# A change to a kernel

A Trainium2 kernel in raw Bass. Each change is traced through the code before it is run; then its result is given, and at the end why.

## The inputs

From the reference program:

~~~python
kernel_name = 'mk_gnn_resnorm_d1_gnn_r8_7ff9af'
~~~

The reference program's inputs, by name, type and shape:

~~~text
x: float32 [1250, 768]
src: int32 [40000]
dst: int32 [40000]
edge_type_3: int32 [40000]
L0_gnn_W1: float32 [3, 768, 768]
L0_gnn_q1: float32 [768, 4]
L0_gnn_k1: float32 [768, 4]
L0_gnn_b1: float32 [768]
L0_gnn_W2: float32 [3, 768, 768]
L0_gnn_q2: float32 [768, 1]
L0_gnn_k2: float32 [768, 1]
L0_gnn_b2: float32 [768]
~~~

## The kernel

This version passes the check below. Parts that the changes do not touch are left out, as marked.

~~~python
import itertools
from contextlib import ExitStack
import concourse.bass as bass
from concourse import mybir
P = 128
F32 = mybir.dt.float32
F32R = mybir.dt.float32r
BF16 = mybir.dt.bfloat16
I32 = mybir.dt.int32
U32 = mybir.dt.uint32
U16 = mybir.dt.uint16
ALU = mybir.AluOpType
# ... lines 13 to 15 left out
Z_EPS = 1e-16
# ... lines 17 to 22 left out
def rgat(nc, x, src, dst, etype, W1, q1, k1, b1, W2, q2, k2, b2, out):
    N, F = x.shape
# ... lines 25 to 28 left out
    KT = F // P
    NT = (N + P - 1) // P
    NP = NT * P
    U1 = 2 * R * NT
    TAIL = N - (NT - 1) * P
    RS = R * NT
# ... lines 35 to 37 left out
    HC = F // 2 + QC2
    HF = F // 2
    EP = 80
    EC = E // EP
    NW = NP // WIN
    SW = NW // 2
    WM = RS * WIN
    RUNL = RUN * P
    PADL = RUNL
# ... lines 47 to 58 stand in the diff
    assert EP * EC == E and R == 3 and H == 4 and WM * 2 <= 512 and NW <= 2 * P and HD * 2 == HF
    UNITS = [(b, t) for t0 in (0, DT) for b in range(2) for t in range(t0, t0 + DT)] + [(b, t) for b in range(2, 2 * R) for t in range(NT)]
    NU = len(UNITS)
    FIRSTU = [min(u for u, (b, t) in enumerate(UNITS) if b == b_) for b_ in range(2 * R)]
    LASTU = [max(u for u, (b, t) in enumerate(UNITS) if b == b_) for b_ in range(2 * R)]
    QKB = 3
# ... lines 65 to 71 stand in the diff
        def sb(name, shape, dt=F32):
            return ctx.enter_context(nc.sbuf_tensor(name, shape, dt))
        def sem(name):
# ... lines 75 to 83 stand in the diff
        b1b, b2b = bb[:, 0:F], bb[:, F:2 * F]
        zm = sb("zm", [P, 512], BF16)
        NMISC = max(2 * F, WM // 2 + P // 2 + KT * 2 * H + NT * (QC + R * H) + NT * R * H + 4 * NT * H + NT * QC)
        misc_at = nc.sbuf_base
        misc = sb("misc", [P, NMISC])
# ... lines 89 to 95 stand in the diff
            assert at[0] <= NMISC
            return misc[:, at[0] - n:at[0]]
        i_m = early(WM // 2).bitcast(BF16)
        i_s = early(P // 2).bitcast(BF16)
        qv1 = early(KT * 2 * H).rearrange("p (k h) -> p k h", k=KT)
# ... lines 101 to 105 left out
        qk2t = sb("qk2t", [P, NT, QC2])
# ... lines 107 to 112 left out
        ps = [ctx.enter_context(nc.psum_tensor(f"ps{i}", [P, 512], F32)) for i in range(8)]
        def cut(at, n):
            assert at + n <= ARENA, (at, n)
            return ar[:, at:at + n]
        WS = KT * F
        wslot = [cut(i * WS, WS).rearrange("p (k f) -> p k f", k=KT) for i in range(2)]
        pos = [2 * WS]
        def take(n):
            pos[0] += n
            return cut(pos[0] - n, n)
# ... lines 123 to 147 left out
        pos[0] = 2 * WS
# ... lines 149 to 154 left out
        pos[0] = 0
        NX = 5
# ... lines 157 to 159 left out
        e1_at = pos[0]
        e1 = [take(2 * DH).rearrange("p (h d) -> p h d", h=2) for _ in range(5)]
        e1 = [e1[-1]] + e1[:-1]
        assert e1_at + 4 * 2 * DH >= 2 * WS and e1_at <= WS
        hst = take(DT * HF).rearrange("p (t f) -> p t f", t=DT)
        hmn = take(DT * HF).rearrange("p (t f) -> p t f", t=DT)
        abr_at = pos[0]
        abr = take(R * 4 * DH).rearrange("p (r c d) -> p r c d", r=R, c=4)
        def take_r(name, n):
            pos[0] += -pos[0] % 8
            take(n)
# ... lines 171 to 177 stand in the diff
        NRAW, KR = 4, 2
        def fp32r(name, at, n):
            assert at + n <= ARENA
            return nc.alloc_sbuf_tensor_at(name, [P, n], F32R, offset=arena_at + at * 4)
        w2_raw = [cut(at, n).rearrange("p (k f) -> p k f", k=KT) for at, n in ((AT_A0, WS2[0]), (AT_A1, WS2[1]))]
        w2_lo = [fp32r(f"w2_lo{i}", at, n)[:, :].rearrange("p (k f) -> p k f", k=KT) for i, (at, n) in enumerate(((AT_A0, WS2[0]), (AT_A1, WS2[1])))]
        w2_hi = [fp32r(f"w2_hi{i}", at, n)[:, :].rearrange("p (k f) -> p k f", k=KT) for i, (at, n) in enumerate(((AT_B0, WS2[0]), (AT_B1, WS2[1])))]
        xt_hi = fp32r("xt_hi", AT_HI, NT * F)[:, :].rearrange("p (t k s) -> p t k s", t=NT, k=KT)
        xt_lo = nc.alloc_sbuf_tensor_at("xt_lo", [P, NT * F], F32R, offset=xT_at)[:, :].rearrange("p (t k s) -> p t k s", t=NT, k=KT)
        stg2 = [fp32r("stg2_0", AT_STG, F), nc.alloc_sbuf_tensor_at("stg2_1", [P, F], F32R, offset=b1b_at),
                nc.alloc_sbuf_tensor_at("stg2_2", [P, F], F32R, offset=misc_at)]
        stg2 = [s[:, :].rearrange("p (a f) -> p a f", a=2) for s in stg2]
        NSTG = len(stg2)
        raw2 = [cut(AT_RAW + i * KR * HF, KR * HF).rearrange("p (k f) -> p k f", k=KR) for i in range(NRAW)]
        qrow = [cut(AT_ROW, F), cut(AT_RAW + NRAW * KR * HF, F)]
        assert AT_RAW + NRAW * KR * HF + F <= AT_W
        Mk2 = cut(AT_RAW, R * NP).rearrange("p (h d) -> p h d", h=R)
        cneg2 = [misc[:, F:F + NP // 2].bitcast(BF16), cut(AT_ROW, NP // 2).bitcast(BF16), b2b[:, 0:NP // 2].bitcast(BF16)]
        NM2 = len(cneg2)
        w2p = misc[:, F + NP // 2:F + NP // 2 + 3 * KT * QC2].rearrange("p (b k c) -> p b k c", b=3, k=KT)
        assert AT_RAW + R * NP <= AT_W
        NG = 3
# ... lines 200 to 248 stand in the diff
        xr_in = [sem(f"xr_in{i}") for i in range(NX)]
        ab_in = [sem(f"ab_in{i}") for i in range(R)]
        xres_in = [sem(f"xres_in{i}") for i in range(NXR)]
        w2_in = [sem(f"w2_in{i}") for i in range(2)]
        raw_in = [sem(f"raw_in{i}") for i in range(NRAW)]
        x2_out = [sem(f"x2_out{i}") for i in range(NSTG)]
        x2_in = [sem(f"x2_in{i}") for i in range(NX2)]
# ... lines 256 to 269 left out
        CPH = KT // KR
        NDOT = 2 * R * CPH
        DOT_AT = {7 + (7 * c) // 6: c for c in range(NDOT)}
        COL_AT = max(DOT_AT) + 1
        QK_AT = FIRSTU[QKB]
# ... lines 275 to 282 stand in the diff
        RING = NX
        PAIRS = NW // 2
        PRE = 4
        WT_AT = {(i - PRE) * 7 // 3: i for i in range(PRE, R * KT)}
        WQ_AT = {p + 2: i for p, i in WT_AT.items()}
# ... lines 288 to 304 left out
        def bank1(g, i):
            return ps[(DT * g + i) % 8]
        def ht_banks(g):
            return bank1(g + 1, DT), bank1(g + 1, DT + 1)
        NB1 = 4
        def unit1_bank(u):
            return ps[2 + u % NB1]
        def wt_bank(i):
# ... lines 313 to 326 stand in the diff
            return w_in[n % 2], 16 * (n // 2 + 1)
        def used(n):
            if n < R:
                return S["wq_done"], (n + 1) * KT
            return S["t_done"], (n - R + 1) * 2 * NT
        block = ctx.enter_context(nc.Block())
        @block.sync
        def _(sp):
            for t, a in ((dsti, dst), (srci, src), (eti, etype)):
                sp.dma_start(t[0:EP, :], a.rearrange("(p c) -> p c", p=EP)).then_inc(S["edges_in"], 16)
            sp.dma_start(qv1[:, :, 0:H], q1.rearrange("(k p) h -> p k h", p=P), allow_slow_non_contiguous=True).then_inc(S["qv_in"], 16)
            sp.dma_start(qv1[:, :, H:2 * H], k1.rearrange("(k p) h -> p k h", p=P), allow_slow_non_contiguous=True).then_inc(S["qv_in"], 16)
            sp.wait_ge(S["code_ready"], 1)
            sp.dma_start(code_d[0:E].rearrange("(p c) -> p c", p=EP), code[0:EP, :]).then_inc(S["code_out"], 16)
            sp.dma_start(code_d[E:E + PADL].rearrange("(a c) -> a c", a=1), f1[0:1, 0:PADL]).then_inc(S["code_out"], 16)
            sp.wait_ge(S["x_zero"], 1)
            sp.dma_start(x_sb[:, 0:XG, :], x[0:XG * P, :].rearrange("(t p) f -> p t f", p=P)).then_inc(S["x_in"], 16)
# ... lines 344 to 349 left out
            def load_w2(b):
                if b >= 2:
                    sp.wait_ge(S["t_done"], U1 + LASTU[b - 2] + 1)
                w = W2[b // 2].rearrange("(k p) f -> p k f", p=P)[:, :, (b % 2) * HF:(b % 2 + 1) * HF]
                sp.dma_start(w2_raw[b % 2][:, :, 0:HF], w).then_inc(w2_in[b % 2], 16)
            def load_raw(c):
                r, b, k0 = c // (2 * CPH), c // CPH % 2, c % CPH * KR
                if c >= NRAW:
                    sp.wait_ge(S["dot"], 2 * KR * (c - NRAW + 1))
# ... lines 359 to 362 left out
            sp.dma_start(w_b0[:, :, 0:HF], W1[0].rearrange("(k p) f -> p k f", p=P)[:, :, 0:HF]).then_inc(S["b0_in"], 16)
# ... lines 364 to 373 left out
            for u, (b, t) in enumerate(UNITS1):
                if u == AB1_AT:
# ... lines 376 to 380 left out
                    sp.wait_ge(S["t_done"], 4 * NT)
                    for i in range(NX):
                        sp.dma_start(xring[i], xr_d[i, 0]).then_inc(xr_in[i], 16)
                sp.wait_ge(S["t_evac"], u + 1)
                sp.dma_start(xr_d[b // 2 * NT + t, b % 2], stg1[u % NS1]).then_inc(xr_out[u % NS1], 16)
                if u == 2 * NT - 1:
                    load_w(5)
# ... lines 388 to 393 stand in the diff
                    with sp.Fori(0 if g or r else 1, NT // NX) as j:
                        for i in range(NX):
                            sp.wait_ge(S["a_used"], j * NX + ((g * R + r) * NT + i + 1))
                            sp.dma_start(xring[i], xr_d[bass.ds(j * NX + (r * NT + i), 1), hp].squeeze(0)).then_inc(xr_in[i], 16)
                    sp.wait_ge(S["e_ready"], (g * R + r + 1) * NT)
                    if g + 1 < NG1:
                        load_ab1(g + 1, r)
                    elif r == 0:
                        load_w2(0)
                    elif r == R - 1:
                        load_w2(1)
            def load_ab2(g, r):
                d0, d1 = PARTS[g]
                sp.dma_start(ab2r[:, r, :, 0:d1 - d0], ab2_d[r * 2:r * 2 + 2, d0:d1].partition_broadcast(P)).then_inc(ab_in[r], 16)
# ... lines 408 to 414 stand in the diff
                else:
                    q = next(q for q in range(s - 1, -1, -1) if x2_slot(q)[0] == i)
                    sp.wait_ge(S["a_used"], RING + NST + q + 1)
# ... lines 418 to 423 stand in the diff
            for u, (b, t) in enumerate(UNITS):
                if u == AB2_AT:
                    ab_store(L2)
                    for r in range(R):
                        load_ab2(0, r)
                sp.wait_ge(S["t_evac"], U1 + u + 1)
                n = b // 2 * NT + t
                sp.dma_start(xr2_d[n][:, :, b % 2 * HF:(b % 2 + 1) * HF], stg2[u % NSTG].bitcast(F32)).then_inc(x2_out[u % NSTG], 16)
                if u == 6:
                    sp.wait_ge(S["h_tr"], 3 * NG1)
                    sp.dma_start(qrow[1], k2.rearrange("f h -> h f").broadcast_to([P, F])).then_inc(S["row_in"], 16)
                    for c in range(NRAW):
                        load_raw(c)
                for b_ in range(2, 2 * R):
                    if u == LASTU[b_ - 2]:
# ... lines 439 to 477 stand in the diff
            pool.wait_ge(S["pool_ready"], 1)
            io = dict(allow_small_or_imprecise_dtypes=True)
            nc.gpsimd.affine_select(out=ident[:, :], in_=ident[:, :], compare_op=ALU.not_equal, fill=1.0,
                                    base=0, pattern=[[-1, P]], channel_multiplier=1).then_inc(S["consts"], 1)
            nc.gpsimd.iota(wrow, [[1, NW]], base=0, channel_multiplier=0, **io).then_inc(S["consts"], 1)
            nc.gpsimd.iota(small[:, 0:2], [[SW, 2]], base=0, channel_multiplier=1, **io).then_inc(S["consts"], 1)
            nc.gpsimd.memset(onesf[:, :], 1.0).then_inc(S["consts"], 1)
            nc.gpsimd.iota(wid, [[SW, 2], [0, RUN], [1, SW]], base=0, channel_multiplier=0, **io).then_inc(S["consts"], 1)
            nc.gpsimd.iota(i_m[:, :], [[1, WM]], base=0, channel_multiplier=0, **io).then_inc(S["consts"], 1)
            nc.gpsimd.iota(i_s[:, :], [[1, P]], base=0, channel_multiplier=0, **io).then_inc(S["consts"], 1)
            nc.gpsimd.memset(zm[:, :], 0.0).then_inc(S["consts"], 1)
            pool.wait_ge(S["code_out"], 32)
            pool.wait_ge(S["row_ready"], 1)
            for s in range(2):
                nc.gpsimd.indirect_dma_start(rowb[0:SW, s, :], None, code_d[0:E].rearrange("(p c) -> p c", c=EC),
                                             bass.IndirectOffsetOnAxis(smalli[0:SW, s:s + 1], 0)).then_inc(S["rows_in"], 16)
# ... lines 494 to 501 left out
        def _(act):
            copy = ACT.Copy
            n = 0
            for t0 in range(0, NT, XG):
                for kt in range(KT):
                    w = min(XG, NT - t0) * P
                    act.wait_ge(S["x_tr"], n + 1)
                    nc.scalar.activation(xT[:, kt, t0 * P:t0 * P + w], ps[n % 2][:, 0:w], copy).then_inc(S["xt_ready"], 1)
                    n += 1
            def wq_out(i):
# ... lines 512 to 514 left out
                nc.scalar.activation(o, ps[6 + i % 2][:, 0:2 * H].rearrange("p (a h) -> p a h", a=2), copy).then_inc(S["wq_ready"], 1)
# ... lines 516 to 522 left out
            def transform_out(u):
# ... lines 524 to 526 left out
                act.wait_ge(S["t_done"], u + 1)
# ... lines 528 to 531 left out
                if b == 0:
                    nc.scalar.activation(qk1t[:, t, :], v[:, HF:HF + QC], copy)
                    nc.scalar.activation(ks1[:, t, :], v[:, HF + QC // 2:HF + QC], copy, scale=SLOPE).then_inc(S["qk_ready"], 1)
                nc.scalar.activation(o, v[:, 0:HF].rearrange("p (h c) -> p h c", h=2), copy).then_inc(S["t_evac"], 1)
            def mask1(i):
                if i == 0:
                    act.wait_ge(S["ct_final"], 1)
                    act.wait_ge(S["t_done"], NT)
                if i >= NCN:
                    act.wait_ge(S["mk_step"], (i - NCN + 1) * H)
                nc.scalar.activation(cneg[i % NCN], Ct[:, i, :], copy, bias=-BIG, scale=2 * BIG).then_inc(S["mk_cneg"], 1)
# ... lines 543 to 546 left out
            act.sem_inc(S["c_ready"], 2)
# ... lines 548 to 573 left out
            def ht_out(g, c):
# ... lines 575 to 578 left out
                nc.scalar.activation(xTt[:, dh * DT + 4, hp * 3 + c, :], b[:, 0:P], copy, bias=-1.0).then_inc(S["ht_ready"], 1)
# ... lines 580 to 582 left out
            for g in range(NG1):
                hp, dh = group1(g)
                for r in range(R):
                    act.wait_ge(ab_in[r], 16 * (g + 1))
                    for t in range(NT):
                        if g == 0 and r == 0 and t == 1:
                            act.wait_ge(S["t_done"], U1)
                        step = g * RS + r * NT + t
                        act.wait_ge(S["a_used"], step + 1)
# ... lines 592 to 601 left out
            def w2_upper(b, i):
                act.wait_ge(w2_in[b % 2], 16 * (b // 2 + 1))
                if b >= 2:
                    act.wait_ge(S["t_done"], U1 + LASTU[b - 2] + 1)
                if b == 1:
                    act.wait_ge(S["a_used"], RING + NST)
                nc.scalar.activation(w2_hi[b % 2][:, 3 * i:3 * i + 3, 0:HF], w2_raw[b % 2][:, 3 * i:3 * i + 3, 0:HF], copy).then_inc(S["w2_hi_ready"], 1)
            def xt_upper(t):
                lo, hi = t * F, (t + 1) * F - 1
                last_x = 5 if hi >= e2_at else hi // XB + 1
                if lo < e2_at:
                    act.wait_ge(S["a_used"], RING + NST - 5 + last_x)
                if hi >= e2_at and lo < e1_at:
                    act.wait_ge(S["e2_free"], NST + 2)
                if hi >= e1_at:
                    act.wait_ge(S["a_used"], RING + NST - 5 + min(5, (hi - e1_at) // (2 * DH) + 2))
                if t >= DT:
                    act.wait_ge(S["ht_ready"], 3 * NG1)
                nc.scalar.activation(xt_hi[:, t], xTt[:, t], copy).then_inc(S["xt_hi_ready"], 1)
            def unit_out(u):
                b, t = UNITS[u]
                act.wait_ge(S["t_done"], U1 + u + 1)
                if b == QKB:
                    nc.scalar.activation(qk2t[:, t, :], unit_bank(u)[:, HF:HC], copy).then_inc(S["qk2_ready"], 1)
# ... lines 626 to 629 left out
                nc.scalar.activation(stg2[u % NSTG][:, 0, :], unit_bank(u)[:, 0:HF], copy).then_inc(S["x2_hi_ready"], 1)
# ... lines 631 to 633 left out
            def mask2(i):
                t, r = i // R, i % R
                if i >= NM2:
                    act.wait_ge(S["mk2_step"], i - NM2 + 1)
                nc.scalar.activation(cneg2[i % NM2], Ct[:, r * NT + t, :], copy, bias=-BIG, scale=2 * BIG).then_inc(S["mk2_mask"], 1)
# ... lines 639 to 651 left out
            for u in range(2, NU):
# ... lines 653 to 659 left out
                if u == COL_AT:
                    act.wait_ge(S["col_sum"], 1)
                    nc.scalar.activation(w2_hi[1][:, :, HF:HC], w2p[:, 2], copy).then_inc(S["col_hi"], 1)
                if u == LASTU[QKB]:
                    act.wait_ge(S["qk2_ready"], NT)
                    nc.scalar.activation(ks2[:, :, :], qk2t[:, :, R:QC2], copy, scale=SLOPE)
                if u + 1 in MAX2:
                    for i in range(masks, MAX2[u + 1]):
                        mask2(i)
# ... lines 669 to 688 stand in the diff
                act.wait_ge(S["am_ready"], n + 1)
                if n >= NG:
                    act.wait_ge(S["a_used"], RING + NST + n - NG + 1)
                nc.scalar.activation(g_hi[n % NG][:, 0:d1 - d0], g1[n % NG][:, 0:d1 - d0], copy).then_inc(S["ah_ready"], 1)
            for g, (d0, d1) in enumerate(PARTS):
                w = d1 - d0
                for j in range(RS):
# ... lines 696 to 699 left out
                    if n >= NG:
                        act.wait_ge(S["a_ready"], NST + n - NG + 1)
                    nc.scalar.activation(g1[n % NG][:, 0:w], ab2r[:, r, 0, 0:w], ACT.Exp, bias=qk2t[:, t, R + r:R + r + 1])
                    nc.scalar.activation(g2[n % 2][:, 0:w], ab2r[:, r, 1, 0:w], ACT.Exp, bias=ks2[:, t, r:r + 1]).then_inc(S["e_ready"], 1)
# ... lines 704 to 722 stand in the diff
            pe.wait_ge(S["consts"], 8)
            pe.wait_ge(S["ranks"], 1)
            for s in range(2):
                last = mm(ps[7][0:SW, s:s + 1], G[0:EP, s * SW:(s + 1) * SW], onesf[0:EP, 0:1], start=True, stop=True)
            last.then_inc(S["ranks"], 1)
            n = 0
            for t0 in range(0, NT, XG):
                if t0 == 0:
                    pe.wait_ge(S["x_in"], 16)
# ... lines 732 to 747 left out
            def wt_transposes(i):
# ... lines 749 to 753 left out
                if i == 1:
                    pe.wait_ge(S["edi_ready"], 1)
# ... lines 756 to 759 left out
            def wq_product(i):
# ... lines 761 to 763 left out
                else:
                    pe.wait_ge(S["row_ready"], 1)
                    pe.wait_ge(S["qv_in"], 32)
# ... lines 767 to 770 left out
            def unit1_step(u, kt):
                b, t = UNITS1[u]
                if kt == 0:
                    if u == 0:
                        pe.wait_ge(S["b0_in"], 16)
# ... lines 776 to 784 left out
                if kt == KT - 1:
                    last.then_inc(S["t_done"], 1)
            def unit(u):
                b, t = UNITS[u]
                w = HC if b == QKB else HF
                if u == FIRSTU[b]:
                    pe.wait_ge(S["w2_ready"], 2 * (b + 1))
                    if b == QKB:
                        pe.wait_ge(S["col_lo"], 1)
# ... lines 794 to 799 left out
                if u >= NB2:
                    pe.wait_ge(S["t_evac"], U1 + u - NB2 + 1)
# ... lines 802 to 804 left out
                last.then_inc(S["t_done"], 1)
# ... lines 806 to 811 left out
            mm(ps[1][0:1, 0:1], small[:, 8:9], onesf[:, 0:1], start=True, stop=True).then_inc(S["flag_tot"], 1)
            pe.sem_inc(S["c_done"], 2)
# ... lines 814 to 852 left out
            def mk2_transpose(t):
                if t == 0:
                    pe.wait_ge(S["mk2_step"], RS)
                if t >= 2:
                    pe.wait_ge(S["mk2_red"], t - 1)
                for r in range(R):
                    last = nc.tensor.transpose(ps[(7, 0)[t % 2]][:, r * P:(r + 1) * P], Mk2[:, r, t * P:(t + 1) * P], ident[:, :])
                last.then_inc(S["mk2_tr"], 1)
# ... lines 861 to 881 left out
            pe.sem_inc(S["a_used"], RING)
            pe.wait_ge(S["ab_rows"], 1)
            pe.wait_ge(S["t_evac"], U1 - 1)
            for g in range(NG1):
                if g == 1:
                    pe.wait_ge(S["t_evac"], U1)
                if g >= 2:
                    pe.wait_ge(S["ht_ready"], 3 * (g - 1))
                def step(r, t, tiles):
# ... lines 891 to 903 left out
                    if tiles[-1] == DT - 1:
                        last.then_inc(S["a_used"], 1)
                step(0, 0, range(3))
                step(0, 0, range(3, DT))
                for r in range(R):
                    for t in range(NT):
                        if r == R - 1 and t in HT_AT and g:
                            h_transposes(g - 1, HT_AT.index(t))
                        if r or t:
                            step(r, t, range(DT))
            for u in range(NU):
# ... lines 915 to 917 left out
                    if 0 <= t < NT:
                        mk2_transpose(t)
                if u == AB2_AT:
                    ab_transposes(L2)
# ... lines 922 to 959 stand in the diff
            links = [0]
            def link(ins):
                links[0] += 1
                ins.then_inc(S["chain"], 1)
                dve.wait_ge(S["chain"], links[0])
            V.memset(x_sb[:, NT - 1, :], 0.0).then_inc(S["x_zero"], 1)
            V.memset(f1[0:1, 0:PADL], float(2047 * CODE_DST)).then_inc(S["chain"], 1)
            links[0] += 1
            dve.wait_ge(S["edges_in"], 48)
            link(V.scalar_tensor_tensor(tmpf[0:EP, :], eti[0:EP, :], float(CODE_TYPE), srci[0:EP, :], ALU.mult, ALU.add))
            link(V.scalar_tensor_tensor(code[0:EP, :], dsti[0:EP, :], float(CODE_DST), tmpf[0:EP, :], ALU.mult, ALU.add))
            dve.sem_inc(S["code_ready"], 1)
            dve.wait_ge(S["consts"], 8)
            link(V.tensor_scalar(wrow, wrow, float(WIN * CODE_DST), None, ALU.mult))
            link(V.tensor_scalar(small[:, 2:4], small[:, 0:2], float(WIN * CODE_DST), None, ALU.mult))
            V.tensor_scalar(G[0:EP, :], wrow[0:EP, :], code[0:EP, 0:1], None, ALU.is_gt).then_inc(S["ranks"], 1)
            dve.wait_ge(S["ranks"], 2)
            link(V.tensor_scalar(small[0:SW, 4:6], ps[7][0:SW, 0:2], -1.0, 0.0, ALU.add, ALU.max))
            V.tensor_copy(smalli[0:SW, 0:2], small[0:SW, 4:6]).then_inc(S["row_ready"], 1)
            dve.wait_ge(S["rows_in"], 32)
# ... lines 980 to 997 left out
            dve.sem_inc(S["edi_ready"], 1)
# ... lines 999 to 1008 left out
            V.tensor_copy(smalli[0:1, 4:5], ps[1][0:1, 0:1]).then_inc(S["flag_ready"], 1)
# ... lines 1010 to 1022 left out
            with dve.If(held < E):
# ... lines 1024 to 1027 left out
                dve.sem_inc(S["fb_used"], 1)
                with dve.Fori(0, NW) as w:
                    dve.sem_inc(S["fb_free"], 1)
                    V.tensor_scalar(wid_[0:EP, 0:EC], f0_[0:EP, 0:EC], float(WIN * CODE_DST), wrow[0:EP, bass.ds(w, 1)], ALU.mult, ALU.is_equal).then_inc(S["fb_c"], 1)
                    dve.wait_ge(S["fb_c"], w * 2 + 1)
                    V.scalar_tensor_tensor(mcode_[0:EP, 0:EC], f1_[0:EP, 0:EC], 1.0, wid_[0:EP, 0:EC], ALU.add, ALU.mult).then_inc(S["fb_c"], 1)
# ... lines 1034 to 1041 left out
                    V.tensor_copy(Ct[:, :, bass.ds(w * WIN, WIN)], ps[0][:, 0:WM].rearrange("p (a b) -> p a b", b=WIN)).then_inc(S["fb_evac"], 1)
                    dve.wait_ge(S["fb_evac"], w + 1)
                fb_links = links[0] - before
            with dve.Else():
                dve.sem_inc(S["chain"], fb_links)
# ... lines 1047 to 1064 left out
            def reduce1(u, t):
                i = u * NT + t
                dve.wait_ge(S["mk_tr"], i + 1)
                V.reduce_max(mk1[:, t, u, :], ps[MKB[i % 4]][:, 0:H * P].rearrange("p (c s) -> p c s", c=H), AX).then_inc(S["mk_red"], 1)
            def reduce2(t):
                dve.wait_ge(S["mk2_tr"], t + 1)
                V.reduce_max(mk2[:, t, :, 0], ps[(7, 0)[t % 2]][:, 0:R * P].rearrange("p (c s) -> p c s", c=R), AX).then_inc(S["mk2_red"], 1)
# ... lines 1072 to 1093 left out
            dve.sem_inc(S["ct_final"], 1)
# ... lines 1095 to 1129 left out
            def elu(g):
                dve.wait_ge(S["h_exp"], g + 1)
                V.scalar_tensor_tensor(hst, hst, 0.0, hmn, ALU.max, ALU.add).then_inc(S["h_ready"], 1)
# ... lines 1133 to 1145 left out
            def w2_lower(b, i):
                o = slice(3 * i, 3 * i + 3)
                dve.wait_ge(S["w2_hi_ready"], 2 * b + i + 1)
                V.tensor_tensor(w2_lo[b % 2][:, o, 0:HF], w2_raw[b % 2][:, o, 0:HF], w2_hi[b % 2][:, o, 0:HF], ALU.subtract).then_inc(S["w2_ready"], 1)
            def xt_lower(t):
                dve.wait_ge(S["xt_hi_ready"], t + 1)
                V.tensor_tensor(xt_lo[:, t], xTt[:, t], xt_hi[:, t], ALU.subtract).then_inc(S["xt_lo_ready"], 1)
            def x2_lower(u):
                dve.wait_ge(S["x2_hi_ready"], u + 1)
                V.tensor_tensor(stg2[u % NSTG][:, 1, :], unit_bank(u)[:, 0:HF], stg2[u % NSTG][:, 0, :], ALU.subtract).then_inc(S["t_evac"], 1)
            def dots(c):
                r, b, k0 = c // (2 * CPH), c // CPH % 2, c % CPH * KR
                dve.wait_ge(raw_in[c % NRAW], 16 * (c // NRAW + 1))
                for kt in range(KR):
                    for v in range(2):
                        i = 2 * KR * c + 2 * kt + v
                        if i >= 2:
                            dve.wait_ge(S["dot"], i - 1)
                        V.scalar_tensor_tensor(ps[1 + v][:, 0:HF], raw2[c % NRAW][:, kt, :], 1.0, qrow[v][:, b * HF:(b + 1) * HF], ALU.mult, ALU.mult,
                                               accum_out=w2p[:, b, k0 + kt, v * R + r:v * R + r + 1]).then_inc(S["dot"], 1)
            def maximum2(i):
                t, r = i // R, i % R
                dve.wait_ge(S["qk2_ready"], t + 1)
                dve.wait_ge(S["mk2_mask"], i + 1)
# ... lines 1170 to 1172 left out
                else:
                    dve.wait_ge(S["mk2_step"], i - R + 1)
                    last = V.scalar_tensor_tensor(Mk2[:, r, 0:N], cneg2[i % NM2][:, 0:N], k, Mk2[:, r, 0:N], ALU.min, ALU.max)
                last.then_inc(S["mk2_step"], 1)
# ... lines 1177 to 1189 left out
            for c in range(3):
                o = slice(c * P, (c + 1) * P)
                dve.wait_ge(S["h_exp"], NG1 + c)
                V.scalar_tensor_tensor(hst[:, :, o], hst[:, :, o], 0.0, hmn[:, :, o], ALU.max, ALU.add).then_inc(S["h_ready"], 1)
# ... lines 1194 to 1196 left out
            for u in range(2, NU):
# ... lines 1198 to 1202 left out
                if u in DOT_AT:
                    if DOT_AT[u] == 0:
                        dve.wait_ge(S["row_in"], 32)
                        dve.wait_ge(S["ht_ready"], 3 * NG1)
                    dots(DOT_AT[u])
                if u == COL_AT:
                    dve.wait_ge(S["dot"], 2 * KR * NDOT)
                    V.tensor_tensor(w2p[:, 2], w2p[:, 0], w2p[:, 1], ALU.add).then_inc(S["col_sum"], 1)
                    dve.wait_ge(S["col_sum"], 1)
                    dve.wait_ge(S["col_hi"], 1)
                    V.tensor_tensor(w2_lo[1][:, :, HF:HC], w2p[:, 2], w2_hi[1][:, :, HF:HC], ALU.subtract).then_inc(S["col_lo"], 1)
# ... lines 1214 to 1222 left out
            def attention2(g, j):
                d0, d1 = PARTS[g]
                w, n = d1 - d0, g * RS + j
                dve.wait_ge(S["e_ready"], NST + n + 1)
                v = g1[n % NG][:, 0:w]
                link(V.tensor_tensor(v, v, g2[n % 2][:, 0:w], ALU.max))
# ... lines 1229 to 1241 stand in the diff
                dve.wait_ge(S["ah_ready"], n + 1)
                if n >= NG:
                    dve.wait_ge(S["a_used"], RING + NST + n - NG + 1)
                V.tensor_tensor(g_lo[n % NG][:, 0:w], g1[n % NG][:, 0:w], g_hi[n % NG][:, 0:w], ALU.subtract).then_inc(S["a_ready"], 1)
# ... lines 1246 to 1252 stand in the diff
                dve.wait_ge(xres_in[m % NXR], 16 * (m // NXR + 1))
# ... lines 1254 to 1279 stand in the diff
            links[0] += 1
            dve.wait_ge(S["chain"], links[0])
            for g in range(NPART):
# ... lines 1283 to 1309 stand in the diff
    import numpy as _np
    import concourse.bacc as _bacc
    from concourse import mybir as _mybir
    from concourse.bass_utils import run_bass_kernel_spmd as _run
    nc = _bacc.Bacc("TRN2", target_bir_lowering=False, num_devices=1)
    arrays, args = {}, []
    for name in _INS:
        a = _np.ascontiguousarray(inputs[name])
        arrays[f"in_{name}"] = a
        args.append(nc.dram_tensor(f"in_{name}", a.shape, _mybir.dt.from_np(a.dtype), kind="ExternalInput").ap())
# ... lines 1320 to 1323 left out
~~~

## The check

Each version is built for the chip and then run in the instruction-level simulator with its race detector on. The run must end, and the outputs must be finite and agree with the reference within bounds. A version can fail by a data race, a semaphore race, a deadlock, NaN or inf, wrong values, a read of memory that it has not written, or a refusal by the build. The simulator fills memory that was never written with NaN and refuses most reads of bytes that still belong to an earlier tile.

## Change 1, to the kernel above

~~~diff
--- before.py
+++ after.py
@@ -47,12 +47,14 @@
     XB = 2 * (HD + 1)
     DH = NP // 2
     DT = NT // 2
-    XW = 2 * F
-    NPART = 3
-    CUTS = [(112, 112, 112, 80), (112, 112, 112, 80), (112, 112, 98, 96)]
-    NSUB = len(CUTS[0])
+    XO = 8
+    XW = 2 * (F + XO)
+    CUTS = [(128, 128, 128, 128), (128, 128, 128), (128, 128, 98)]
+    NPART = len(CUTS)
+    NS = [len(c) for c in CUTS]
+    M0 = [0] + list(itertools.accumulate(NS))
     STARTS = [0] + list(itertools.accumulate(c for cuts in CUTS for c in cuts))
-    SUBS = [[(STARTS[g * NSUB + i], STARTS[g * NSUB + i + 1]) for i in range(NSUB)] for g in range(NPART)]
+    SUBS = [[(STARTS[M0[g] + i], STARTS[M0[g] + i + 1]) for i in range(NS[g])] for g in range(NPART)]
     PARTS = [(s[0][0], s[-1][1]) for s in SUBS]
     PART = max(d1 - d0 for d0, d1 in PARTS)
     assert STARTS[-1] == N
@@ -65,7 +67,7 @@
     UNITS1 = [(b, t) for b in range(2 * R) for t in range(NT)]
     code_d = nc.dram_tensor("code_d", [E + PADL], F32).ap()
     xr_d = nc.dram_tensor("xr_d", [RS, 2, P, XB], F32).ap()
-    xr2_d = nc.dram_tensor("xr2_d", [RS, P, 2, F], F32).ap()
+    xr2_d = nc.dram_tensor("xr2_d", [RS, P, 2, F + XO], F32).ap()
     ab_d = nc.dram_tensor("ab_d", [QC, NP], F32).ap()
     ab2_d = nc.dram_tensor("ab2_d", [QC2, NP], F32).ap()
     with ExitStack() as ctx:
@@ -75,9 +77,9 @@
             return ctx.enter_context(nc.semaphore(name))
         Ct = sb("Ct", [P, RS, NP], U16)
         xT_at = nc.sbuf_base
-        xflat = sb("xT", [P, KT * NP])
-        xT = xflat[:, :].rearrange("p (k s) -> p k s", k=KT)
-        xTt = xflat[:, :].rearrange("p (t k s) -> p t k s", t=NT, k=KT)
+        xflat = sb("xT", [P, NT // 2 * XW])[:, 0:KT * NP]
+        xT = xflat.rearrange("p (k s) -> p k s", k=KT)
+        xTt = xflat.rearrange("p (t k s) -> p t k s", t=NT, k=KT)
         ident = sb("ident", [P, P])
         b1b_at = nc.sbuf_base
         bb = sb("bb", [P, 4 * XB])
@@ -89,7 +91,7 @@
         ARENA = 22456
         ar = sb("arena", [P, ARENA])
         arena_at = nc.sbuf_base - ARENA * 4
-        onesf = sb("onesf", [P, 2])
+        onesf = sb("onesf", [P, XO])
         at = [0]
         def early(n):
             at[0] += n
@@ -171,7 +173,8 @@
             return nc.alloc_sbuf_tensor_at(name, [P, n], F32R, offset=arena_at + (pos[0] - n) * 4)
         WS2 = [KT * HF, KT * HC]
         AT_W = -(-abr_at // 8) * 8
-        AT_HI, AT_STG, AT_B1, AT_A0 = 0, NT * F, NT * F + F, AT_W
+        AT_HI, AT_STG, AT_A0 = 0, NT // 2 * XW, AT_W
+        AT_B1 = AT_STG + F
         AT_RAW = AT_B1 + WS2[1]
         AT_B0, AT_A1 = AT_A0 + WS2[0], AT_A0 + 2 * WS2[0]
         AT_ROW = AT_A1 + -(-WS2[1] // 8) * 8
@@ -200,49 +203,37 @@
         pos[0] = AT_A0
         ab2r = take(R * 2 * PART).rearrange("p (r c d) -> p r c d", r=R, c=2)
         g1 = [take(PART) for _ in range(NG)]
-        g2 = [take(PART) for _ in range(2)]
         assert pos[0] <= AT_A1
         pos[0] = AT_RAW
-        zacc = [take(PART) for _ in range(2)]
-        assert pos[0] <= AT_RAW + NP
-        pos[0] = AT_RAW + NP
         g_hi = [take_r(f"g_hi{i}", PART) for i in range(NG)]
         g_lo = [take_r(f"g_lo{i}", PART) for i in range(NG)]
         assert pos[0] <= AT_W
         pos[0] = AT_A1
-        oT = take(KT * PART).rearrange("p (k d) -> p k d", k=KT)
+        g2 = [take(PART) for _ in range(2)]
+        NSUB = max(NS)
         st6 = take(NSUB * 12).rearrange("p (t s) -> p t s", t=NSUB)
         mv = small[:, 40:40 + NSUB * 2].rearrange("p (t s) -> p t s", t=NSUB)
-        xres = [cut(AT_STG + i * F, F) for i in range(NSUB)] + [b1b[:, :]] + [misc[:, i * F:(i + 1) * F] for i in range(2)]
+        xres = [cut(AT_STG + i * F, F) for i in range(4)] + [b1b] + [misc[:, i * F:(i + 1) * F] for i in range(2)]
         NXR = len(xres)
-        assert AT_STG + NSUB * F <= AT_RAW
+        assert AT_STG + 4 * F <= AT_RAW
         x2ring = []
         for i in range(NT // 2):
             x2ring.append(fp32r(f"x2a{i}", AT_HI + i * XW, XW))
             x2ring.append(nc.alloc_sbuf_tensor_at(f"x2b{i}", [P, XW], F32R, offset=xT_at + i * XW * 4))
         NX2 = len(x2ring)
-        KEPT = [5, 12, 19, 26]
-        NRING = NX2 - len(KEPT)
         def x2_slot(s):
-            g, n = s // RS, s % RS
-            if n in KEPT:
-                return NRING + KEPT.index(n), 1
-            m = g * (RS - len(KEPT)) + n - sum(k < n for k in KEPT)
-            return m % NRING, m // NRING + 1
-        LOADS = [s for s in range(NPART * RS) if s < RS or s % RS not in KEPT]
-        AFTER = {}
-        for s in LOADS:
-            if s % RS not in KEPT and x2_slot(s)[1] > 1:
-                AFTER[next(q for q in range(s - 1, -1, -1) if x2_slot(q)[0] == x2_slot(s)[0])] = s
+            return s % NX2, s // NX2 + 1
+        LOADS = list(range(NPART * RS))
+        AFTER = {s - NX2: s for s in LOADS[NX2:]}
         FIRST = [s for s in LOADS if s not in AFTER.values()]
         BANK2 = (4, 5, 6, 3)
-        names = """edi_ready ct_final b0_in x2_hi_ready am_ready ah_ready z_acc ot_act o_tr edges_in x_in qv_in bias_in consts x_zero code_ready code_out ranks row_ready rows_in
+        names = """edi_ready wide_out ct_final b0_in x2_hi_ready am_ready ah_ready o_done edges_in x_in qv_in bias_in consts x_zero code_ready code_out ranks row_ready rows_in
         off_ready runs_in run_tr flag_sum flag_tot flag_ready x_tr xt_ready wt_tr wt_ready wq_done wq_ready
         qk_ready qk2_ready oh c_done c_ready fb_built fb_used fb_done fb_free fb_c fb_evac t_done t_evac
         ones_in mk_step mk_cneg mk_tr mk_red ab_ready ab_tr ab_rows ab_out e_ready e2_free a_ready a_used
         h_sum o_sum h_lin h_exp h_ready h_tr ht_ready o_var o_std o_ready o_out chain pool_ready
         xb_ready o_norm x_rest w2_hi_ready w2_ready xt_hi_ready xt_lo_ready
-        dot col_sum col_hi col_lo mk2_mask mk2_step mk2_tr mk2_red row_in ot_dve""".split()
+        dot col_sum col_hi col_lo mk2_mask mk2_step mk2_tr mk2_red row_in""".split()
         S = {n: sem(n) for n in names}
         w_in = [sem(f"w_in{i}") for i in range(2)]
         xr_out = [sem(f"xr_out{i}") for i in range(NS1)]
@@ -275,8 +266,9 @@
         MAX2 = {u: min(RS, 3 * (u - QK_AT) // 2) for u in range(QK_AT, NU)}
         MK2_AT, MK2_N, AB2_AT = 52, 3, 57
         LAST = NPART - 1
-        OUT_AT = [2, 5, 8, 11]
-        ROWS_AT = [j + 4 for j in OUT_AT]
+        ROWS_AT, STAT_AT, BIAS_AT = 1, 3, 24
+        TILE_BANKS = ((0, 1), (2, 7), (4, 5), (6, 3))
+        TILE_PAIR = [(0, 1, 2, 3), (0, 1, 2), (3, 0, 1)]
         DEV_AT, SCALE_AT, NORM_AT, STORE_AT = 18, 19, 21, 23
         NG1 = 4
         NST = NG1 * RS
@@ -313,14 +305,14 @@
             return 4 if i % 2 == 0 else 2
         def unit_bank(u):
             return ps[BANK2[u % NB2]]
-        def row_banks(g, i):
-            return ((ps[6], ps[7]), (ps[0], ps[1]), (ps[2], ps[3]), (ps[4], ps[5]))[i if g == LAST else 0]
+        def tile_banks(g, i):
+            return [ps[b] for b in TILE_BANKS[TILE_PAIR[g][i]]]
         def group1(g):
             return g % 2, g // 2
         def store_out(sp, g, i):
             d0, d1 = SUBS[g][i]
-            sp.wait_ge(S["o_ready"], g * NSUB + i + 1)
-            sp.dma_start(out[d0:d1, :], xres[(g * NSUB + i) % NXR][0:d1 - d0, :]).then_inc(S["o_out"], 16)
+            sp.wait_ge(S["o_ready"], M0[g] + i + 1)
+            sp.dma_start(out[d0:d1, :], xres[(M0[g] + i) % NXR][0:d1 - d0, :]).then_inc(S["o_out"], 16)
         def weights(n):
             return wslot[n % 2]
         def landed(n):
@@ -388,6 +380,8 @@
             for i in range(NS1):
                 sp.wait_ge(xr_out[i], 16 * U1 // NS1)
             sp.dma_start(b1b[:, :], b1.rearrange("(a f) -> a f", a=1).broadcast_to([P, F])).then_inc(S["bias_in"], 16)
+            for a in range(2):
+                sp.dma_start(xr2_d[:, :, a, F:F + XO].rearrange("n p c -> p n c"), onesf[:, :].unsqueeze(1).broadcast_to([P, RS, XO])).then_inc(S["wide_out"], 16)
             for g in range(NG1):
                 hp, dh = group1(g)
                 for r in range(R):
@@ -408,7 +402,7 @@
             def load_x2(s):
                 i, use = x2_slot(s)
                 if s in FIRST:
-                    sp.wait_ge(S["t_done"], U1 + LASTU[4] + 2 * (i // 2) + 3)
+                    sp.wait_ge(S["t_done"], U1 + LASTU[4] + 2 + min(NT - 1, ((i // 2 + 1) * XW - 1) // F))
                     if s % NT == 0:
                         for p in range(NSTG):
                             sp.wait_ge(x2_out[p], 16 * len([u for u, (b, t) in enumerate(UNITS) if b // 2 <= s // NT and u % NSTG == p]))
@@ -418,6 +412,8 @@
                     if s < RS and s % NT == 0:
                         for p in range(NSTG):
                             sp.wait_ge(x2_out[p], 16 * len([u for u, (b, t) in enumerate(UNITS) if b // 2 <= s // NT and u % NSTG == p]))
+                if s == 0:
+                    sp.wait_ge(S["wide_out"], 32)
                 sp.dma_start(x2ring[i][:, :].bitcast(F32).rearrange("p (a f) -> p a f", a=2), xr2_d[s % RS]).then_inc(x2_in[i], 16)
             sp.wait_ge(S["e_ready"], NST)
             sp.dma_start(qrow[0], q2.rearrange("f h -> h f").broadcast_to([P, F])).then_inc(S["row_in"], 16)
@@ -439,39 +435,40 @@
                         load_w2(b_)
                 if u - 1 in DOT_AT and DOT_AT[u - 1] + NRAW < NDOT:
                     load_raw(DOT_AT[u - 1] + NRAW)
-                if u in (LASTU[4] + 2, LASTU[4] + 4, LASTU[4] + 6):
+                if u in (LASTU[4] + 3, LASTU[4] + 5, LASTU[4] + 7):
                     for s in range(2):
-                        load_x2(FIRST[u - LASTU[4] - 2 + s])
+                        load_x2(FIRST[u - LASTU[4] - 3 + s])
             sp.wait_ge(S["mk2_step"], RS)
             sp.dma_start(b2b[:, :], b2.rearrange("(a f) -> a f", a=1).broadcast_to([P, F])).then_inc(S["bias_in"], 16)
             for s in FIRST[6:]:
                 load_x2(s)
             def load_x(g, i):
                 d0, d1 = SUBS[g][i]
-                m = g * NSUB + i
+                m = M0[g] + i
                 if m >= NXR:
-                    sp.wait_ge(S["o_out"], 16 * NSUB * ((m - NXR) // NSUB + 1))
+                    sp.wait_ge(S["o_out"], 16 * NS[0])
                 sp.dma_start(xres[m % NXR][0:d1 - d0, :], x[d0:d1, :]).then_inc(xres_in[m % NXR], 16)
             for s in range(NPART * RS):
                 g, j = divmod(s, RS)
                 if s in AFTER:
                     load_x2(AFTER[s])
                 if g == 0 and 8 <= j < 8 + 2 * NXR and j % 2 == 0:
-                    load_x((j - 8) // 2 // NSUB, (j - 8) // 2 % NSUB)
-                if g and j == STORE_AT + NSUB:
-                    for m in range(NXR + (g - 1) * NSUB, min(NXR + g * NSUB, NPART * NSUB)):
-                        load_x(m // NSUB, m % NSUB)
+                    m = (j - 8) // 2
+                    load_x(0 if m < NS[0] else 1, m - (0 if m < NS[0] else NS[0]))
+                if g == LAST and j == 8:
+                    for i in range(NS[LAST]):
+                        load_x(LAST, i)
                 if j >= NT and j % NT == 0 and g < LAST:
                     sp.wait_ge(S["e_ready"], NST + g * RS + j)
                     load_ab2(g + 1, j // NT - 1)
                 if j == 0 and g:
                     sp.wait_ge(S["e_ready"], NST + g * RS)
                     load_ab2(g, R - 1)
-                if g and STORE_AT <= j < STORE_AT + NSUB:
+                if g and STORE_AT <= j < STORE_AT + NS[g - 1]:
                     store_out(sp, g - 1, j - STORE_AT)
-            for i in range(NSUB):
+            for i in range(NS[LAST]):
                 store_out(sp, LAST, i)
-            sp.wait_ge(S["o_out"], 16 * NSUB * NPART)
+            sp.wait_ge(S["o_out"], 16 * M0[NPART])
         @block.gpsimd
         def _(pool):
             nc.gpsimd.memset(ident[:, :], 0.0).then_inc(S["pool_ready"], 1)
@@ -669,20 +666,13 @@
                         masks = i + 1
                 if u == AB2_AT - 1:
                     ab_rows(L2)
-            def upper_out(g, k0, k1):
-                d0, d1 = PARTS[g]
-                act.wait_ge(S["a_used"], RING + NST + (g + 1) * RS)
-                if g:
-                    act.wait_ge(S["o_tr"], NSUB * g)
-                for k in range(k0, k1):
-                    nc.scalar.activation(oT[:, k, 0:d1 - d0], ps[k][:, 0:d1 - d0], copy).then_inc(S["ot_act"], 1)
             def deviations(g, i0, i1):
-                act.wait_ge(S["o_var"], g * NSUB + i1)
+                act.wait_ge(S["o_var"], M0[g] + i1)
                 nc.scalar.activation(mv[:, i0:i1, 1], mv[:, i0:i1, 1], ACT.Sqrt).then_inc(S["o_std"], i1 - i0)
             def normalise(g, i):
                 k = SUBS[g][i][1] - SUBS[g][i][0]
-                o = xres[(g * NSUB + i) % NXR][0:k, :]
-                act.wait_ge(S["o_norm"], g * NSUB + i + 1)
+                o = xres[(M0[g] + i) % NXR][0:k, :]
+                act.wait_ge(S["o_norm"], M0[g] + i + 1)
                 nc.scalar.activation(o, o, ACT.Identity, bias=mv[0:k, i, 0:1], scale=mv[0:k, i, 1:2]).then_inc(S["o_ready"], 1)
             def upper(n):
                 d0, d1 = PARTS[n // RS]
@@ -704,19 +694,16 @@
                     if n:
                         upper(n - 1)
                     if g:
-                        if j == 2:
-                            upper_out(g - 1, 0, KT)
                         if j == DEV_AT:
-                            deviations(g - 1, 0, NSUB)
-                        if NORM_AT <= j < NORM_AT + NSUB:
+                            deviations(g - 1, 0, NS[g - 1])
+                        if NORM_AT <= j < NORM_AT + NS[g - 1]:
                             normalise(g - 1, j - NORM_AT)
             upper(NPART * RS - 1)
-            upper_out(LAST, 0, KT // 2)
-            for i in range(NSUB):
+            for i in range(NS[LAST]):
                 deviations(LAST, i, i + 1)
                 if i:
                     normalise(LAST, i - 1)
-            normalise(LAST, NSUB - 1)
+            normalise(LAST, NS[LAST] - 1)
         @block.tensor
         def _(pe):
             mm = nc.tensor.matmul
@@ -922,38 +909,28 @@
                 unit(u)
             pe.wait_ge(S["ab_rows"], 2)
             pe.wait_ge(S["t_evac"], U1 + NU)
-            def rows_out(g, i):
-                d0, d1 = SUBS[g][i]
-                c = d0 - PARTS[g][0]
-                a, b = row_banks(g, i)
-                pe.wait_ge(S["z_acc"], (g + 1) * RS)
-                pe.wait_ge(S["ot_act"], KT * (g + 1) if g < LAST else KT * g + KT // 2)
-                if g == LAST:
-                    pe.wait_ge(S["ot_dve"], KT // 2)
-                if i and g < LAST:
-                    pe.wait_ge(S["o_sum"], g * NSUB + i)
-                mm(a[0:d1 - d0, 400:401], zacc[g % 2][:, c:c + d1 - d0], onesf[:, 0:1], start=True, stop=True)
-                for k in range(KT):
-                    last = nc.tensor.transpose((a, b)[k // 3][0:d1 - d0, (k % 3) * P:(k % 3 + 1) * P], oT[:, k, c:c + d1 - d0], ident[:, :])
-                last.then_inc(S["o_tr"], 1)
-            for g, (d0, d1) in enumerate(PARTS):
-                w = d1 - d0
+            for g in range(NPART):
                 for j in range(RS):
                     n = g * RS + j
-                    if g and j in OUT_AT:
-                        rows_out(g - 1, OUT_AT.index(j))
                     pe.wait_ge(S["a_ready"], NST + n + 1)
                     slot, use = x2_slot(n)
                     pe.wait_ge(x2_in[slot], 16 * use)
-                    hi, lo, xs = g_hi[n % NG][:, 0:w], g_lo[n % NG][:, 0:w], x2ring[slot]
-                    for k in range(KT):
+                    xs = x2ring[slot]
+                    for i, (d0, d1) in enumerate(SUBS[g]):
+                        c, k = d0 - PARTS[g][0], d1 - d0
+                        banks = tile_banks(g, i)
                         if g and j == 0:
-                            pe.wait_ge(S["ot_act"], KT * (g - 1) + k + 1)
-                        for m, (x_, a) in enumerate(((xs[:, k * P:(k + 1) * P], hi), (xs[:, k * P:(k + 1) * P], lo), (xs[:, F + k * P:F + (k + 1) * P], hi))):
-                            last = mm(ps[k][:, 0:w], x_, a, start=j == 0 and m == 0, stop=j == RS - 1 and m == 2)
-                    last.then_inc(S["a_used"], 1)
-            for i in range(NSUB):
-                rows_out(LAST, i)
+                            p = TILE_PAIR[g][i]
+                            q = max(q for q in range(g) if p in TILE_PAIR[q])
+                            pe.wait_ge(S["o_sum"], M0[q] + TILE_PAIR[q].index(p) + 1)
+                        hi, lo = (v[n % NG][:, c:c + k] for v in (g_hi, g_lo))
+                        for m, (a, x0) in enumerate(((hi, 0), (hi, F + XO), (lo, 0))):
+                            for b in range(2):
+                                wide = HF + 2 if b and x0 == 0 else HF
+                                last = mm(banks[b][0:k, 0:wide], a, xs[:, x0 + b * HF:x0 + b * HF + wide], start=j == 0 and m == 0, stop=j == RS - 1 and m == 2)
+                        if j == RS - 1:
+                            last.then_inc(S["o_done"], 1)
+                    pe.sem_inc(S["a_used"], 1) if j == RS - 1 else last.then_inc(S["a_used"], 1)
         @block.vector
         def _(dve):
             V = nc.vector
@@ -1229,13 +1206,6 @@
                 V.scalar_tensor_tensor(v, v, 1.0, Ct[:, j, d0:d1], ALU.min, ALU.mult).then_inc(S["am_ready"], 1)
                 if n:
                     lower(n - 1)
-                z = zacc[g % 2][:, 0:w]
-                dve.wait_ge(S["am_ready"], n + 1)
-                if j == 0:
-                    V.tensor_copy(z, v).then_inc(S["z_acc"], 1)
-                else:
-                    dve.wait_ge(S["z_acc"], n)
-                    V.tensor_tensor(z, z, v, ALU.add).then_inc(S["z_acc"], 1)
             def lower(n):
                 d0, d1 = PARTS[n // RS]
                 w = d1 - d0
@@ -1246,7 +1216,7 @@
             z2 = small[:, 16:16 + NSUB]
             def bias2(g, i):
                 k = SUBS[g][i][1] - SUBS[g][i][0]
-                m = g * NSUB + i
+                m = M0[g] + i
                 o = xres[m % NXR][0:k, :]
                 if m == 0:
                     dve.wait_ge(S["bias_in"], 32)
@@ -1254,26 +1224,26 @@
                 V.tensor_tensor(o, o, b2b[0:k, :], ALU.add).then_inc(S["xb_ready"], 1)
             def rows2(g, i):
                 k = SUBS[g][i][1] - SUBS[g][i][0]
-                o = xres[(g * NSUB + i) % NXR]
-                banks = row_banks(g, i)
-                dve.wait_ge(S["o_tr"], g * NSUB + i + 1)
-                link(V.tensor_scalar(z2[0:k, i:i + 1], banks[0][0:k, 400:401], Z_EPS, None, ALU.add))
+                o = xres[(M0[g] + i) % NXR]
+                banks = tile_banks(g, i)
+                dve.wait_ge(S["o_done"], M0[g] + i + 1)
+                link(V.tensor_scalar(z2[0:k, i:i + 1], banks[1][0:k, HF:HF + 1], Z_EPS, None, ALU.add))
                 link(V.reciprocal(z2[0:k, i:i + 1], z2[0:k, i:i + 1]))
-                dve.wait_ge(S["xb_ready"], g * NSUB + i + 1)
+                dve.wait_ge(S["xb_ready"], M0[g] + i + 1)
                 for b in range(2):
                     last = V.scalar_tensor_tensor(o[0:k, b * HF:(b + 1) * HF], banks[b][0:k, 0:HF], z2[0:k, i:i + 1],
                                                   o[0:k, b * HF:(b + 1) * HF], ALU.mult, ALU.add)
                 last.then_inc(S["o_sum"], 1)
             def statistics(g, i):
                 k = SUBS[g][i][1] - SUBS[g][i][0]
-                dve.wait_ge(S["o_sum"], g * NSUB + i + 1)
+                dve.wait_ge(S["o_sum"], M0[g] + i + 1)
                 for b in range(2):
-                    last = V.bn_stats(st6[0:k, i, b * 6:(b + 1) * 6], xres[(g * NSUB + i) % NXR][0:k, b * HF:(b + 1) * HF])
+                    last = V.bn_stats(st6[0:k, i, b * 6:(b + 1) * 6], xres[(M0[g] + i) % NXR][0:k, b * HF:(b + 1) * HF])
                 link(last)
                 link(V.bn_aggr(mv[0:k, i, :], st6[0:k, i, :]))
                 V.tensor_scalar(mv[0:k, i, 1:2], mv[0:k, i, 1:2], LN_EPS, None, ALU.add).then_inc(S["o_var"], 1)
             def scales(g, i0, i1):
-                dve.wait_ge(S["o_std"], g * NSUB + i1)
+                dve.wait_ge(S["o_std"], M0[g] + i1)
                 link(V.reciprocal(mv[:, i0:i1, 1], mv[:, i0:i1, 1]))
                 V.scalar_tensor_tensor(mv[:, i0:i1, 0], mv[:, i0:i1, 0], -1.0, mv[:, i0:i1, 1], ALU.mult, ALU.mult).then_inc(S["o_norm"], i1 - i0)
             V.memset(mv[:, :, :], 1.0).then_inc(S["chain"], 1)
@@ -1283,27 +1253,22 @@
                 for j in range(RS):
                     attention2(g, j)
                     if g:
-                        if j + 1 in ROWS_AT:
-                            bias2(g - 1, ROWS_AT.index(j + 1))
-                        if j in ROWS_AT:
-                            rows2(g - 1, ROWS_AT.index(j))
-                            statistics(g - 1, ROWS_AT.index(j))
+                        if j == ROWS_AT:
+                            for i in range(NS[g - 1]):
+                                rows2(g - 1, i)
+                        if STAT_AT <= j < STAT_AT + NS[g - 1]:
+                            statistics(g - 1, j - STAT_AT)
                         if j == SCALE_AT:
-                            scales(g - 1, 0, NSUB)
-                    if g == LAST and RS - NSUB <= j < RS - 1:
-                        bias2(g, j - RS + NSUB)
+                            scales(g - 1, 0, NS[g - 1])
+                    if BIAS_AT <= j < BIAS_AT + NS[g]:
+                        bias2(g, j - BIAS_AT)
             lower(NPART * RS - 1)
-            dve.wait_ge(S["a_used"], RING + NST + NPART * RS)
-            for k in range(KT // 2, KT):
-                d0, d1 = PARTS[LAST]
-                V.tensor_copy(oT[:, k, 0:d1 - d0], ps[k][:, 0:d1 - d0]).then_inc(S["ot_dve"], 1)
-            bias2(LAST, NSUB - 1)
-            for i in range(NSUB):
+            for i in range(NS[LAST]):
                 rows2(LAST, i)
                 statistics(LAST, i)
                 if i:
                     scales(LAST, i - 1, i)
-            scales(LAST, NSUB - 1, NSUB)
+            scales(LAST, NS[LAST] - 1, NS[LAST])
 _INS = ["x", "src", "dst", "edge_type_3", "L0_gnn_W1", "L0_gnn_q1", "L0_gnn_k1", "L0_gnn_b1",
         "L0_gnn_W2", "L0_gnn_q2", "L0_gnn_k2", "L0_gnn_b2"]
 def kernel(**inputs):
~~~

### Trace

1. Hunks in order.
- Sizes: XO=8, XW, CUTS, NPART, NS, M0, SUBS.
- DRAM: xr2_d rows widened to F+XO.
- SBUF: xT grows to NT//2*XW, onesf to 8 columns; AT_STG, AT_B1 and AT_RAW shift; g2, g_hi and g_lo move; zacc and oT go.
- Ring: KEPT goes, so x2_slot, AFTER and FIRST change.
- Semaphores: wide_out and o_done arrive; z_acc, ot_act, ot_dve and o_tr go.
- Schedule: ROWS_AT, STAT_AT, BIAS_AT, TILE_BANKS, TILE_PAIR.
- SP: ones columns stored to xr2_d; load_x2, load_x and store_out re-indexed.
- ACT: upper_out removed.
- PE: attention becomes the stationary operand, x2 the moving one, over eight banks; `a_used` is incremented differently at j == RS-1.
- DVE: z accumulation removed; rows2 reads matmul banks.

2. Constants. The old cuts sum to 1250, so N=1250, NT=10, NP=1280. The arena fits F=768, KT=6, HF=384, HC=390, RS=30. New cuts: 512+384+354=1250. NS=[4,3,3], M0=[0,4,7,10], PART=512, XW=1552, NX2=10.

3. Arena. AT_STG=7760, AT_B1=8528, AT_RAW=8528+2340=10868. AT_ROW+F=ARENA gives AT_ROW=21688, so AT_A1=19344 and AT_A0=AT_W=14736. ab2r 3072 plus g1 1536 from 14736 ends at 19344, exactly AT_A1: the assert holds. g_hi and g_lo start at 10872 and end at 13944. Mk2 ends at 14708, below 14736. xres ends at 7760+3072=10832, below AT_RAW. g2 and st6 end at 20416. All fp32r starts are multiples of 8.

4. SBUF total. Growth is 80*4 in xT plus 24 in onesf, 344 bytes. The large tensors come to: Ct 76800, xT 31040, arena 89824, misc 6144, bb 6176, zm 1024, ident 512, onesf 32; sum 211552 against about 208 KiB. The remaining small tensors (small, qk2t, ks2, mk2) are partly left out; the visible ones need several hundred bytes. It probably fits, though the total cannot be completed.

5. Does g2 at AT_A1 overwrite weights of block 5 while PE reads them? ACT's printed unit_out waits `t_done` U1+u+1. The call in the 2..NU-1 loop is in left-out lines, but x2_hi_ready must come from every unit, and ACT's exps follow that loop. With unit 59 waited for, the weights are free. g_hi over Mk2: upper(0) waits am_ready, which DVE raises after its reductions of the PE transposes. Free as well.

6. Initial ring loads. Slot 0 covers xt_hi words 0..1551, tiles 0 to 2. The wait is U1+LASTU[4]+2+2, meaning block 5's tile 2 is done. Slots 2/3 reach 3103, tile 4, wait +6; slots 4/5 reach tile 6, wait +8; the last clamps to tile 9, wait +11. SP calls at LASTU[4]+3, +5, +7 after waiting t_evac of that unit, so the first six cannot block. x2b4 ends at 7760, inside the enlarged xT.

7. Ones columns. Both wide_out DMAs write [128,30,8] into columns 768..775 of each plane. onesf is filled under consts, which PE awaited long before the t_evac that SP has seen. load_x2(0) waits wide_out 32 and later loads follow on SP. Unit stores touch 0..767 only. Unprinted uses of a whole onesf view cannot be judged.

8. Products. For hi with x0=0, b=1 the slice is 384:770, giving two ones columns and width 386, within a 512-word bank. The x-low product uses 776 and width 384. The lo product uses x0=0 and width 386 again. Column 384 of the second bank gets the sum of hi+lo, the needed z. start is set only at j=0, m=0, once per bank, and nothing else is open in that bank, so the zero-region rule in the Trainium skill's PSUM page is respected. Output is d by feature, as rows2 expects.

9. Bank reuse. g=0 takes all eight banks. Before it PE has t_evac U1+NU, ab_rows 2, and a_ready raised after DVE's reads of banks 7 and 0. g=1 tiles use pairs 0,1,2 and wait o_sum 1,2,3. g=2 uses pair 3 (q=0, o_sum 4), pair 0 (o_sum 5), pair 1 (o_sum 6). While DVE reads pair 3, PE is on other banks. In the last part rows2 reads one pair as PE fills another. No collision.

10. Can this deadlock? DVE at n=30 runs lower(29), letting PE finish step 29 and raise o_done 4. At n=31 lower(30) needs a_used of step 27, then rows2(0,*) raises o_sum and frees PE. Statistics at j=3..6, deviations 18, scales 19, normalise 21, store 23: each follows its producer. load_x for g=2 waits o_out 64, exactly the four stores issued by then. bias2 m=0..6 uses loads from j=8..20, before j=24. No cycle.

11. Increment at a part's end: `pe.sem_inc(S["a_used"], 1) if j == RS - 1 else last.then_inc(S["a_used"], 1)`. At j=29 the final matmul carries o_done, and a_used is raised by a separate semaphore instruction. Is that a completion signal? The Trainium skill's PSUM page says semaphore ops are sequencer instructions that wait only for earlier ones to be dispatched. So a_used can reach RING+NST+30 while step 29's matmuls still read.

12. Who relies on it? g_hi[2] and g_lo[2] are next written at n=32; DVE got there through rows2(0,*) and o_done 1..4, and ACT upper(32) waits am_ready 33. Those are ordered otherwise. SP at s=29 does load_x2(39): slot 9, waits a_used RING+NST+30, then DMAs over x2ring[9]. Step 29 reads x2ring[9], and SP has no o_done or o_sum wait. Nothing printed orders the write after those reads. s=59 loads step 69 into slot 9 likewise. The early increment can also stand in for step 28's completion, seen by load_x2(38).

13. Do other printed sem_incs show a stronger meaning? code_ready follows a link that waits on chain, and fb_free in the loop follows the fb_evac wait. `pe.sem_inc(S["c_done"], 2)` follows an unwaited matmul, but its consumers are left out. They do not supply the missing order.

14. Weighing. Layout, values, banks and progress close. The remaining fault is the detached a_used increment, leaving the DMA into x2ring[9] unordered with the step 29 matmuls. It would be reported as a data race, with a semaphore race on a_used as the nearer alternative. If the simulator counts PE's sem_inc as following its matmuls, the version passes. Forecast: a data race, with considerable doubt.

Verdict before the run: it fails with a data race (chance of passing: 45 in 100).

### Result

The version failed with a semaphore race.

~~~text
SemaphoreRace: PE (I-8956) increments semaphore 156:a_used from 154 to 155 and is not ordered after SP (I-1238)'s wait for it >= 153, which can be met by PE (I-8903) (incremented it to 153) and also by this update: on hardware the wait may pass after either.
~~~

## Trying a fix

Steps 11 and 12 found it. With RING+NST = 125, I-8956 is the detached `pe.sem_inc` of step 29 (154 to 155), I-8903 step 27's increment; SP's 153 wait is `load_x2(37)`. PE must first wait for `o_done` `M0[g + 1]`, since the last matmul already carries `o_done`.

~~~diff
--- before.py
+++ after.py
@@ -931,5 +931,9 @@
                         if j == RS - 1:
                             last.then_inc(S["o_done"], 1)
-                    pe.sem_inc(S["a_used"], 1) if j == RS - 1 else last.then_inc(S["a_used"], 1)
+                    if j == RS - 1:
+                        pe.wait_ge(S["o_done"], M0[g + 1])
+                        pe.sem_inc(S["a_used"], 1)
+                    else:
+                        last.then_inc(S["a_used"], 1)
         @block.vector
         def _(dve):
~~~

The wait for 4, 7 or 10 is met by the part's last matmul, which completes after those of earlier steps, so the increment follows every update counted by SP and every read of `x2ring[9]`. Those matmuls are already issued, hence no deadlock. All three part ends share the line. The remaining risk is a fault hidden until now in the later parts, in bank reuse, `xres` slots or values; the counts found there close. Chance of passing: 82 in 100.

The patched version passed the check.

The run confirms that holding the increment behind the part's last matmul removes the race; the patched version was not run on a chip. The patch cures the fault. It gives up an overlap: PE issues nothing of the next part until the last product is done.

## Why change 1 failed

The rule is in the Trainium skill's PSUM page: a sequencer instruction follows the dispatch of earlier instructions, not their completion. On a chip, `lower(29)` has waited only for step 26, so steps 27 and 28 may still be running, and the detached increment can stand in for step 27's. The DMA may then overwrite `x2ring[7]` while it is read. The original `last.then_inc(S["a_used"], 1)` protected every step.

The trace in hindsight. Steps 11 and 12 found the right instruction, but step 14 ranked a data race first. What was assumed is that the early increment matters mainly to the wait for its own value, 155. Step 12 gave one sentence to "stand in for step 28's completion".

A counter does not record whose increment arrived. The waits for 153 and 154 are therefore exposed as well, because the detached increment is ordered neither after those waits nor after the increments that they count. That is a semaphore race.

Step 12 also cleared only `g_hi[2]` and `g_lo[2]`. `lower(30)` and `upper(30)` wait for 153 before rewriting index 0, which step 27 reads, and nothing printed before them orders that. Step 10 used `lower(30)`'s wait only to show progress, which holds, and no later step asked whether the early increment could meet it. The refill of slot 9 named in step 12 has the same cause, and in the patched version it is ordered too.

To carry over. When an increment moves from a matmul to a separate `sem_inc` on a counter that matmuls also raise, find the value guaranteed before it is issued, and check every wait above that value. Where the separate increment can meet a wait that does not count it, that is a semaphore race, unless that increment is ordered after the wait or after the increments that the wait counts. A wait that does count it no longer learns from it that the matmul has completed, unless the issuing engine has waited for that matmul, or drained, before the `sem_inc`.
